# A change to a kernel

A Trainium2 kernel in raw Bass. Each change is traced through the code before it is run; then its result is given, and at the end why.

## The inputs

From the reference program:

~~~python
kernel_name = 'mk_decoder_preln_d1_seqx_r8_756cb6'
~~~

The reference program's inputs, by name, type and shape:

~~~text
x: float32 [4, 256, 256]
ctx_1024: float32 [4, 256, 128]
L0_attn_Wq: float32 [256, 2048]
L0_attn_Wk: float32 [256, 2048]
L0_attn_Wv: float32 [256, 2048]
L0_attn_Wb: float32 [256, 16]
L0_attn_bb: float32 [16]
L0_attn_Wg: float32 [256, 2048]
L0_attn_Wo: float32 [2048, 256]
L0_attn_qconv_w: float32 [2048, 4]
L0_attn_qconv_b: float32 [2048]
L0_attn_kconv_w: float32 [2048, 4]
L0_attn_kconv_b: float32 [2048]
L0_attn_qn_w: float32 [128]
L0_attn_qn_b: float32 [128]
L0_attn_kn_w: float32 [128]
L0_attn_kn_b: float32 [128]
L0_xattn_Wq: float32 [128, 128]
L0_xattn_bq: float32 [128]
L0_xattn_Wk: float32 [128, 128]
L0_xattn_bk: float32 [128]
L0_ffn_gate_weight: float32 [16, 256]
L0_ffn_e_score_correction_bias: float32 [16]
L0_ffn_gate_w: float32 [16, 128, 256]
L0_ffn_up_w: float32 [16, 128, 256]
L0_ffn_down_w: float32 [16, 256, 128]
L0_ffn_sh_gate_w: float32 [256, 256]
L0_ffn_sh_up_w: float32 [256, 256]
L0_ffn_sh_down_w: float32 [256, 256]
~~~

## The kernel

This version passes the check below. Parts that the changes do not touch are left out, as marked.

~~~python
import math
from contextlib import ExitStack
import concourse.bass as bass
from concourse import mybir
F32 = mybir.dt.float32
F32R = mybir.dt.float32r
I32 = mybir.dt.int32
ALU = mybir.AluOpType
ACT = mybir.ActivationFunctionType
AX = mybir.AxisListType
P = 128
B, L, D = 4, 256, 256
T = B * L
TT = T // P
KT = D // P
N = 512
NCH = T // N
BPC = N // L
H = 16
G = 4
NG = H // G
NP = H // 2
PW = 2 * P
RT = TT * 16
# ... lines 25 to 27 left out
E_ROUTED, E_SHARED = 16, 2
E_ALL = E_ROUTED + E_SHARED
# ... lines 30 to 37 left out
def c_values(g, k):
    n = G * g + k if isinstance(g, int) else None
    if n is not None and n < 2:
        return 2 + 8 * n
    return g * (C_HEAD * G) + (C_HEAD * k - 2)
def c_project(g, k):
    last = isinstance(g, int) and G * g + k == H - 1
    return c_values(g, k) + (0 if last else 2)
def c_scores(g, k):
    first = isinstance(g, int) and G * g + k < 2
# ... lines 48 to 59 left out
    def __init__(self, eng, sem, body=0):
        self.eng, self.sem, self.n, self.g, self.body = eng, sem, 0, 0, body
# ... lines 62 to 73 left out
def decoder_layer(nc, x_in, ctx_in, xw_in, xb_in, wb_in, bb_in, w_in, prm_in, wv_in, wo_in,
# ... lines 75 to 78 left out
    with ctx:
        def sb(name, cols, dt=F32, parts=P):
            return ctx.enter_context(nc.sbuf_tensor(name, [parts, cols], dt))
        def sem(name):
            return ctx.enter_context(nc.semaphore(name))
# ... lines 84 to 86 left out
        xT_hi = sb("xT_hi", KT * T, F32R)
        xT_lo = sb("xT_lo", KT * T, F32R)
# ... lines 89 to 91 left out
        w_raw = sb("w_raw", 2 * 3 * D)
        w_hi = sb("w_hi", 2 * 3 * D, F32R)
        w_lo = sb("w_lo", 2 * 3 * D, F32R)
        prm = sb("prm", G * 2 * PRM)
        wv_raw = sb("wv_raw", 2 * KT * PW)
        wv_hi = sb("wv_hi", 2 * KT * PW, F32R)
        wv_lo = sb("wv_lo", 2 * KT * PW, F32R)
        wo_raw = sb("wo_raw", 2 * D)
        wo_hi = sb("wo_hi", 2 * 2 * D, F32R)
        wo_lo = sb("wo_lo", 2 * 2 * D, F32R)
# ... lines 102 to 108 left out
        gate = sb("gate", G * T)
# ... lines 110 to 112 left out
        gated_hi = sb("gated_hi", G * T, F32R)
        gated_lo = sb("gated_lo", G * T, F32R)
# ... lines 115 to 140 left out
        more, same, before, tile_start = (raw[:, i * RT:(i + 1) * RT] for i in range(4))
        top8 = raw[:, 4 * RT:4 * RT + 8 * TT]
        rw_hi, rw_lo = wv_hi[:, 0:KT * H], wv_lo[:, 0:KT * H]
        routeT = gate[0:E_ROUTED, T:2 * T]
        scoreT = gate[0:E_ROUTED, 2 * T:3 * T]
# ... lines 146 to 154 stand in the diff
        p_acc = bank[2:6]
        mix_acc = bank[6:8] + bank[4:6]
        energy = (bank[0], bank[1], bank[0], bank[6])
# ... lines 158 to 161 left out
        ld_w = [sem(f"ld_w{i}") for i in range(2)]
        ld_prm = [sem(f"ld_prm{i}") for i in range(G)]
        ld_wv = [sem(f"ld_wv{i}") for i in range(2)]
        ld_route = [sem(f"ld_route{i}") for i in range(2)]
        a_full, a_copied, gate_drained = sem("a_full"), sem("a_copied"), sem("gate_drained")
        t_full, t_drained = sem("t_full"), sem("t_drained")
        c_full, c_drained = sem("c_full"), sem("c_drained")
        w_hi_ready, w_lo_ready = sem("w_hi_ready"), sem("w_lo_ready")
        wv_hi_ready, wv_lo_ready = sem("wv_hi_ready"), sem("wv_lo_ready")
        down_hi_ready, down_lo_ready = sem("down_hi_ready"), sem("down_lo_ready")
        wo_hi_ready, wo_lo_ready = sem("wo_hi_ready"), sem("wo_lo_ready")
        gated_hi_ready, gated_lo_ready = sem("gated_hi_ready"), sem("gated_lo_ready")
        p_full, p_added = sem("p_full"), sem("p_added")
# ... lines 175 to 184 left out
        x_mix_full, x_mixed = sem("x_mix_full"), sem("x_mixed")
        b_full, b_ready, b_tok_full, b_tok_ready = (
            sem("b_full"), sem("b_ready"), sem("b_tok_full"), sem("b_tok_ready"))
        b_lo_ready, r_lo_ready = sem("b_lo_ready"), sem("r_lo_ready")
        obet_ready, dmask_ready = sem("obet_ready"), sem("dmask_ready")
# ... lines 190 to 196 stand in the diff
        y_full, y_added = sem("y_full"), sem("y_added")
        block = ctx.enter_context(nc.Block())
        @block.sync
        def _(sp):
            for c in range(NCH):
                sp.dma_start(x[:, c * T:(c + 1) * T], x_in[:, c * T:(c + 1) * T]).then_inc(ld_x[c], 16)
            sp.dma_start(xw, xw_in).then_inc(ld["ctx"], 16)
            sp.dma_start(ctxT, ctx_in).then_inc(ld["ctx"], 16)
            sp.dma_start(xb[:, :], xb_in).then_inc(ld["ctx"], 16)
            sp.dma_start(ident[:, :], ident_in).then_inc(ld["const"], 16)
            sp.dma_start(wb, wb_in).then_inc(ld["beta"], 16)
            sp.dma_start(bb, bb_in).then_inc(ld["beta"], 16)
            def load_weights(g, k):
                s = k % 2
                if not (isinstance(g, int) and G * g + k < 2):
                    sp.wait_ge(w_hi_ready, units(g, k, 1, -1))
                    sp.wait_ge(w_lo_ready, units(g, k, 1, -1))
                n = G * g + k
                sp.dma_start(w_raw[:, s * 3 * D:(s + 1) * 3 * D],
                             w_in[bass.ds(n, 1), :, :].rearrange("a p c -> (a p) c")).then_inc(ld_w[s], 16)
            def load_params(g, k):
                s = k % G
                if not (isinstance(g, int) and G * g + k < G):
                    sp.wait_ge(t_drained, units(g, k - G + 1, 8))
# ... lines 221 to 223 left out
            def load_obet(g, k):
                if not (isinstance(g, int) and G * g + k < 1):
                    sp.wait_ge(decay_ready, units(g, k, 1))
# ... lines 227 to 232 left out
            def load_projection(pair):
                if not (isinstance(pair, int) and pair == 0):
                    sp.wait_ge(wo_lo_ready, pair)
# ... lines 236 to 243 left out
            sp.dma_start(tie[:, :], tie_in).then_inc(ld["tie"], 16)
            sp.wait_ge(obet_ready, 2)
            sp.dma_start(obet_rows, obetT).then_inc(ld["obet_rows"], 16)
            sp.wait_ge(ld["obet_rows"], 16)
            load_obet(0, 0)
            def step(g, k):
                n = G * g + k if isinstance(g, int) else None
                if n is None or n + 2 < H:
                    load_params(g, k + 2)
                if k % 2 == 0:
                    if n is None or n + 2 < H:
                        if n != 0:
                            sp.wait_ge(wv_lo_ready, g * 2 + k // 2)
                        load_values(g * 2 + (k // 2 + 1), (k // 2 + 1) % 2)
                    load_projection(g * 2 + k // 2)
                load_weights(g, k + 3)
                if n is None or n + 1 < H:
                    load_obet(g, k + 1)
            step(0, 0)
            step(0, 1)
            for g in range(NG - 1):
                for k in (2, 3):
                    step(g, k)
                for k in (0, 1):
                    step(g + 1, k)
            for k in (2, 3):
                step(NG - 1, k)
            def load_expert(n, s):
# ... lines 272 to 298 stand in the diff
            sp.wait_ge(ld["out"], 16 * (TT // 2))
        @block.gpsimd
        def _(pool):
            def split_low(g, k):
                s = k % 2
                pool.wait_ge(w_hi_ready, units(g, k, 1, 1))
                if not (isinstance(g, int) and G * g + k < 2):
                    pool.wait_ge(a_full, units(g, k - 1, 6))
                w = slice(s * 3 * D, (s + 1) * 3 * D)
                nc.gpsimd.tensor_tensor(w_lo[:, w], w_raw[:, w], w_hi[:, w].bitcast(F32),
                                        ALU.subtract).then_inc(w_lo_ready, 1)
            def low_values(pair, s):
                w = slice(s * N, (s + 1) * N)
                pool.wait_ge(wv_hi_ready, pair + 1)
                nc.gpsimd.tensor_tensor(wv_lo[:, w], wv_raw[:, w], wv_hi[:, w].bitcast(F32),
                                        ALU.subtract).then_inc(wv_lo_ready, 1)
# ... lines 315 to 320 left out
            def gated_low(g, k, c):
                cc = slice(k % G * T + c * N, k % G * T + (c + 1) * N)
                pool.wait_ge(gated_hi_ready, units(g, k, NCH, c + 1))
                nc.gpsimd.tensor_tensor(gated_lo[:, cc], gated[:, c * N:(c + 1) * N], gated_hi[:, cc].bitcast(F32),
                                        ALU.subtract).then_inc(gated_lo_ready, 1)
            def low_projection(pair, s):
                w = slice(s * 2 * D, (s + 1) * 2 * D)
                pool.wait_ge(wo_hi_ready, pair + 1)
                nc.gpsimd.tensor_tensor(wo_lo[:, w], wo_raw[:, :], wo_hi[:, w].bitcast(F32),
                                        ALU.subtract).then_inc(wo_lo_ready, 1)
# ... lines 331 to 343 left out
            def step(g, k):
                pool.wait_ge(rstd_ready, units(g, k, 1, 1))
                if has(g, k - 1):
                    gated_low(*head(g, k - 1), 0)
                if has(g, k + 1):
                    last_tap(*head(g, k + 1), (1,))
                    last_tap(*head(g, k + 1), (2,))
                low_shared(g, k)
                if has(g, k + 1):
                    last_tap(*head(g, k + 1), (3,))
                if has(g, k - 1):
                    gated_low(*head(g, k - 1), 1)
                if has(g, k + 2):
                    last_tap(*head(g, k + 2), (0,))
                if has(g, k + 1):
                    split_low(*head(g, k + 3))
            step(0, 0)
            step(0, 1)
            for g in range(NG - 1):
                for k in (2, 3):
                    step(g, k)
                for k in (0, 1):
                    step(g + 1, k)
            for k in (2, 3):
                step(NG - 1, k)
            def gate_up_low(n, s):
                w = slice(s * 3 * D, s * 3 * D + 2 * D)
                pool.wait_ge(w_hi_ready, n + H)
                nc.gpsimd.tensor_tensor(w_lo[:, w], w_raw[:, w], w_hi[:, w].bitcast(F32),
# ... lines 373 to 410 stand in the diff
                act.wait_ge(ln_rstd, NCH * i + c + 1)
                for t in (G * c, G * c + 1):
                    nc.scalar.activation(x_norm[:, t * D:(t + 1) * D], x[:, t * D:(t + 1) * D],
                                         ACT.Identity, scale=rstd[:, t:t + 1],
                                         bias=nmr[:, t:t + 1]).then_inc(ln_norm_act, 1)
            def half_out(i, c, dst):
                for kt in range(KT):
                    act.wait_ge(ln_full, (NCH * i + c) * KT + kt + 1)
                    nc.scalar.activation(dst[:, kt * T + c * N:kt * T + (c + 1) * N],
                                         bank[2 * c + kt][:, :], ACT.Copy).then_inc(ln_out, 1)
# ... lines 421 to 425 left out
            nc.scalar.activation(wb_hi, wb, ACT.Copy).then_inc(small_split, 1)
            def high(g, k):
                s = k % 2
                w = slice(s * 3 * D, (s + 1) * 3 * D)
                act.wait_ge(ld_w[s], uses(g, k, 2) * 16)
                if not (isinstance(g, int) and G * g + k < 2):
                    act.wait_ge(a_full, units(g, k - 1, 6))
                nc.scalar.activation(w_hi[:, w], w_raw[:, w], ACT.Copy).then_inc(w_hi_ready, 1)
            def high_values(g, k):
# ... lines 435 to 437 left out
                if not (isinstance(g, int) and G * g + k < 2):
                    act.wait_ge(c_full, c_values(g, k - 2) + 2)
                nc.scalar.activation(wv_hi[:, w], wv_raw[:, w], ACT.Copy).then_inc(wv_hi_ready, 1)
# ... lines 441 to 453 left out
            def gates(g, k, some):
                if isinstance(g, int) and G * g + k == 1:
                    act.wait_ge(ld["obet_rows"], 16)
                for c in some:
                    act.wait_ge(a_full, units(g, k, 6, 4 + c + 1))
                    if not (isinstance(g, int) and G * g + k < G - 1):
                        act.wait_ge(c_full, c_scores(g, k - G + 1) + B)
                    nc.scalar.activation(gate[:, (k % G) * T + c * N:(k % G) * T + (c + 1) * N],
                                         a_ring[c % 2][:, :], ACT.Silu).then_inc(gate_drained, 1)
            def silu(g, k, some):
                for u in some:
                    act.wait_ge(conv_done, units(g, k, 4, u + 1))
                    c = conv_of[k % 2][:, u * N:(u + 1) * N]
                    nc.scalar.activation(c, c, ACT.Silu).then_inc(silu_done, 1)
# ... lines 468 to 478 left out
            def affine(g, k, some):
                for u in some:
                    o = (k % G) * 2 * PRM + (u // NCH) * PRM + TAPS + 1
                    act.wait_ge(t_full, units(g, k, 8, 4 + u + 1))
                    if not (isinstance(g, int) and G * g + k < 1):
                        act.wait_ge(c_full, c_scores(g, k - 1) + B)
                    nc.scalar.activation(qk[:, u * N:(u + 1) * N], t_ring[u][:, :], ACT.Identity,
                                         scale=prm[:, o:o + 1], bias=prm[:, o + 1:o + 2]).then_inc(t_drained, 1)
            def gated_high(g, k, c):
                cc = slice(k % G * T + c * N, k % G * T + (c + 1) * N)
                act.wait_ge(c_drained, c_outputs(g, k) + (c + 1))
                nc.scalar.activation(gated_hi[:, cc], gated[:, c * N:(c + 1) * N],
                                     ACT.Copy).then_inc(gated_hi_ready, 1)
            def high_projection(pair, s):
                w = slice(s * 2 * D, (s + 1) * 2 * D)
                act.wait_ge(ld["wo"], pair * 16 + 16)
                nc.scalar.activation(wo_hi[:, w], wo_raw[:, :], ACT.Copy).then_inc(wo_hi_ready, 1)
            high(0, 0)
            act.wait_ge(ld_wv[0], 16)
            nc.scalar.activation(wv_hi[:, 0:N], wv_raw[:, 0:N], ACT.Copy).then_inc(wv_hi_ready, 1)
# ... lines 499 to 533 left out
            def context_att(half):
                for i, u in enumerate(att_units[2 * half:2 * half + 2], 2 * half):
                    act.wait_ge(x_attT_full, i + 1)
                    nc.scalar.activation(attT[:, u * N:(u + 1) * N], bank[i % 2][:, :],
                                         ACT.Copy).then_inc(x_attT_ready, 1)
# ... lines 539 to 542 left out
            def step(g, k):
                shared_high(g, k)
                normalise(g, k, (0,))
                normalise(g, k, (1,))
                normalise(g, k, (2,))
                normalise(g, k, (3,))
                affine(g, k, (0,))
                if has(g, k + 1):
                    gates(*head(g, k + 1), (0,))
                affine(g, k, (1,))
                if has(g, k + 1):
                    silu(*head(g, k + 1), (1,))
                    gates(*head(g, k + 1), (1,))
                affine(g, k, (2,))
                affine(g, k, (3,))
                if has(g, k + 1):
                    silu(*head(g, k + 1), (2,))
                    silu(*head(g, k + 1), (3,))
                if has(g, k + 2):
                    first_taps(*head(g, k + 2), (0,))
                if has(g, k - 1):
                    gated_high(*head(g, k - 1), 1)
                if has(g, k + 2):
                    first_taps(*head(g, k + 2), (1,))
                if has(g, k + 1):
                    high(*head(g, k + 3))
                if has(g, k + 2):
                    silu(*head(g, k + 2), (0,))
                    first_taps(*head(g, k + 2), (2,))
                    first_taps(*head(g, k + 2), (3,))
                if has(g, k + 1):
                    gated_high(g, k, 0)
            step(0, 0)
            step(0, 1)
            for g in range(NG - 1):
                for k in (2, 3):
                    step(g, k)
                for k in (0, 1):
                    step(g + 1, k)
            step(NG - 1, 2)
            g, k = NG - 1, 3
            shared_high(g, k)
            normalise(g, k, range(2 * NCH))
# ... lines 586 to 615 stand in the diff
            context_exp((4, 5))
            context_att(0)
            half_norm(1, 0)
# ... lines 619 to 660 stand in the diff
            def norm_factors(tiles, width, first=0):
                st = stats[:, 6 * first:6 * (first + tiles)].rearrange("p (t s) -> p s t", s=6)
                me, m2e, mo, m2o = st[:, 1, :], st[:, 2, :], st[:, 4, :], st[:, 5, :]
                c = slice(first, first + tiles)
                dif = steps.did(nc.vector.tensor_tensor(s_dif[:, c], me, mo, ALU.subtract))
                nc.vector.tensor_tensor(s_var[:, c], m2e, m2o, ALU.add)
                steps.after(dif)
                a = steps.did(nc.vector.scalar_tensor_tensor(
                    out=s_t[:, c], in0=s_dif[:, c], scalar=width / 4.0, in1=s_dif[:, c],
                    op0=ALU.mult, op1=ALU.mult))
# ... lines 671 to 712 left out
            def half_low(i, c):
                for kt in range(KT):
                    cc = slice(kt * T + c * N, kt * T + (c + 1) * N)
                    dve.wait_ge(ln_out, (NCH * i + c) * KT + kt + 1)
                    nc.vector.tensor_tensor(xT_lo[:, cc], bank[2 * c + kt][:, :], xT_hi[:, cc].bitcast(F32),
                                            ALU.subtract).then_inc(ln_split, 1)
# ... lines 719 to 737 left out
            nc.vector.tensor_tensor(wb_lo, wb, wb_hi.bitcast(F32), ALU.subtract).then_inc(b_lo_ready, 1)
# ... lines 739 to 832 left out
            def step(g, k):
                head_factors(g, k)
                if has(g, k - 1):
                    gated_out(*head(g, k - 1), 1)
                if has(g, k + 1):
                    scale_unit(g, k, 0)
                    taps(*head(g, k + 1), 2)
                    taps(*head(g, k + 1), 3)
                    scale_unit(g, k, 1)
                head_decay(g, k)
                if has(g, k - 2):
                    add_unit(g, k, 0)
                if has(g, k + 1):
                    head_stats(*head(g, k + 1), (0,))
                if has(g, k - 2):
                    add_unit(g, k, 1)
                if has(g, k + 1):
                    head_stats(*head(g, k + 1), (1,))
                decayed(g, k, (0,))
                decayed(g, k, (1,))
                if has(g, k + 1):
                    head_stats(*head(g, k + 1), (2,))
                decayed(g, k, (2,))
                if has(g, k + 2):
                    taps(*head(g, k + 2), 0)
                decayed(g, k, (3,))
                if has(g, k + 1):
                    head_stats(*head(g, k + 1), (3,))
                if has(g, k + 2):
                    taps(*head(g, k + 2), 1)
                gated_out(g, k, 0)
# ... lines 864 to 899 left out
            add_half(1, p_full, p_acc, p_added)
# ... lines 901 to 903 left out
            nc.vector.tensor_tensor(rw_lo, rw, rw_hi.bitcast(F32), ALU.subtract).then_inc(r_lo_ready, 1)
            add_half(0, x_mix_full, mix_acc, x_mixed)
            norm_half(2, 0)
            add_half(1, x_mix_full, mix_acc, x_mixed)
# ... lines 908 to 927 stand in the diff
            def spread(ap, n):
                return ap.unsqueeze(2).broadcast_to([P, TT, n])
            def op(*instructions):
# ... lines 931 to 937 stand in the diff
            op(nc.vector.tensor_tensor(by_tile(choice), by_tile(score),
                                       rb.unsqueeze(1).broadcast_to([P, TT, E_ROUTED]), ALU.add))
# ... lines 940 to 956 left out
               nc.vector.tensor_tensor(s4, other, own, ALU.is_equal))
            op(nc.vector.tensor_tensor(s4, s4, lower, ALU.mult))
# ... lines 959 to 972 stand in the diff
            op(ins)
            least = spread(by_tile(top8)[:, :, TOP_K - 1], E_ROUTED)
            op(nc.vector.tensor_tensor(by_tile(more), by_tile(masked), least, ALU.is_gt),
               nc.vector.tensor_tensor(by_tile(same), by_tile(masked), least, ALU.is_equal))
# ... lines 977 to 988 stand in the diff
            op(nc.vector.tensor_scalar(dn, dn, 1e-20, None, ALU.add))
            op(nc.vector.reciprocal(dn, dn))
# ... lines 991 to 1000 stand in the diff
                nc.vector.tensor_tensor(xs, y_acc[u][:, :], xs, ALU.add).then_inc(y_added, 1)
        @block.tensor
        def _(pe):
            def mm(o, l, r, start, stop):
                return nc.tensor.matmul(o, l, r, start=start, stop=stop)
            def mm3(o, l_hi, l_lo, r_hi, r_lo, start, stop, loose=False):
                nc.tensor.matmul(o, l_hi, r_lo, start=start, stop=False, skip_group_check=loose)
                nc.tensor.matmul(o, l_lo, r_hi, start=False, stop=False, skip_group_check=loose)
                return nc.tensor.matmul(o, l_hi, r_hi, start=False, stop=stop, skip_group_check=loose)
# ... lines 1010 to 1030 left out
            def energies(b):
# ... lines 1032 to 1035 left out
                else:
                    pe.wait_ge(c_drained, c_outputs(NG - 1, G - 1) + 1)
# ... lines 1038 to 1070 left out
            def xs_(t_, kt, a, b):
                return t_[:, kt * T + a:kt * T + b]
            def values_of(at, s, units, split, first=0):
                pe.wait_ge(wv_lo_ready, split)
                for i, u in enumerate(units, first):
# ... lines 1076 to 1084 left out
                    ins.then_inc(c_full, 1)
# ... lines 1086 to 1153 left out
            def project_last(h, u):
# ... lines 1155 to 1161 left out
                for j in range(2):
# ... lines 1163 to 1165 left out
                    if h == 0:
                        mm3(o, gated_hi[:, gt], gated_lo[:, gt], wo_hi[:, w], wo_lo[:, w], j == 0, False,
                            loose=True)
# ... lines 1169 to 1190 left out
            def step(g, k):
                if has(g, k + 1):
                    values_unit(g, k, 0)
                    values_unit(g, k, 1)
                to_features(g, k, (0,))
                if has(g, k - 2):
                    project_out(g, k, (0,))
                to_features(g, k, (1,))
                if has(g, k + 1):
                    project_in(*head(g, k + 1), 2, (0,))
                if has(g, k - 2):
                    project_out(g, k, (1,))
                to_features(g, k, (2,))
                if has(g, k + 1):
                    project_in(*head(g, k + 1), 2, (1,))
                to_features(g, k, (3,))
                if has(g, k + 1):
                    to_tokens(*head(g, k + 1), (0,))
                if has(g, k + 2):
                    project_in(*head(g, k + 2), 0, (0,))
                if has(g, k + 1):
                    to_tokens(*head(g, k + 1), (1,))
                scores(g, k, (0,))
                scores(g, k, (1,))
                if has(g, k + 1):
                    to_tokens(*head(g, k + 1), (2,))
                scores(g, k, (2,))
                if has(g, k + 2):
                    project_in(*head(g, k + 2), 0, (1,))
                scores(g, k, (3,))
                if has(g, k + 1):
                    to_tokens(*head(g, k + 1), (3,))
                outputs(g, k, (0,))
                if has(g, k + 2):
                    project_in(*head(g, k + 2), 1, (0,))
                    project_in(*head(g, k + 2), 1, (1,))
                outputs(g, k, (1,))
# ... lines 1228 to 1274 left out
            def router_logits(c):
                pe.wait_ge(r_lo_ready, 1)
                for kt in range(KT):
                    w = slice(kt * H, (kt + 1) * H)
                    ins = mm3(bank[4 + c][0:E_ROUTED, :], rw_hi[:, w], rw_lo[:, w],
# ... lines 1280 to 1347 stand in the diff
    from concourse.bass_utils import run_bass_kernel_spmd
    a = {k: np.asarray(v) for k, v in inputs.items()}
    def tiles(w):
# ... lines 1351 to 1364 left out
    def up(w):
# ... lines 1366 to 1394 left out
~~~

## The check

Each version is built for the chip and then run in the instruction-level simulator with its race detector on. The run must end, and the outputs must be finite and agree with the reference within bounds. A version can fail by a data race, a semaphore race, a deadlock, NaN or inf, wrong values, a read of memory that it has not written, or a refusal by the build. The simulator fills memory that was never written with NaN and refuses most reads of bytes that still belong to an earlier tile.

## Change 1, to the kernel above

~~~diff
--- before.py
+++ after.py
@@ -146,9 +146,18 @@
         wbc = tap0[:, :]
         silu_g = tok
         prod = conv
-        act_w = gate
-        act_hi, act_lo = gated_hi[:, 0:T], gated_lo[:, 0:T]
+        act_hi, act_lo = gated_hi[:, 0:2 * T], gated_lo[:, 0:2 * T]
         wb_hi, wb_lo = act_hi[:, 0:KT * H], act_lo[:, 0:KT * H]
+        def two(n, c):
+            return slice(n % 2 * T + c * N, n % 2 * T + (c + 1) * N)
+        def weighted(n, c):
+            if n <= E_SHARED:
+                return prod[:, two(n, c)]
+            o = n % 2 * 3 * T + c * N
+            return gate[:, o:o + N]
+        def early(n):
+            return (wv_hi[:, 64:64 + 3 * D], wv_lo[:, 64:64 + 3 * D]) if n == 3 else (
+                wo_hi[:, 0:3 * D], wo_lo[:, 0:3 * D])
         bank = [ctx.enter_context(nc.psum_tensor(f"bank{i}", [P, N], F32)) for i in range(8)]
         a_ring, t_ring, c_ring = bank[0:2], bank[2:6], bank[6:8]
         e_ring, y_acc = bank[0:4], bank[4:8]
@@ -190,7 +199,6 @@
         r_full, r_score = sem("r_full"), sem("r_score")
         r_tok_full, r_tok_ready = sem("r_tok_full"), sem("r_tok_ready")
         r_ready, r_tr_full, r_tr_ready = sem("r_ready"), sem("r_tr_full"), sem("r_tr_ready")
-        ones_ready = sem("ones_ready")
         e_full, g_silu, u_prod = sem("e_full"), sem("g_silu"), sem("u_prod")
         e_weighted, e_hi, e_lo = sem("e_weighted"), sem("e_hi"), sem("e_lo")
         e_down = sem("e_down")
@@ -272,27 +280,31 @@
                 m = n + (H - 1)
                 sp.dma_start(w_raw[:, s * 3 * D:(s + 1) * 3 * D],
                              w_in[bass.ds(m, 1), :, :].rearrange("a p c -> (a p) c")).then_inc(ld_w[s], 16)
-            def expert_split(n):
-                sp.wait_ge(down_lo_ready, n - E_SHARED)
             sp.wait_ge(decay_ready, H)
             sp.dma_start(rw, rw_in).then_inc(ld["router"], 16)
             sp.dma_start(rb, rb_in.broadcast_to([P, E_ROUTED])).then_inc(ld["router"], 16)
             sp.wait_ge(w_lo_ready, H + 2)
             load_expert(4, 1)
+            for n in (5, 6):
+                sp.wait_ge(w_lo_ready, n - 2 + H)
+                load_expert(n, 1 - n % 2)
             sp.wait_ge(r_tr_ready, NCH)
             sp.dma_start(route_rows, routeT).then_inc(ld["route_rows"], 16)
             sp.wait_ge(ld["route_rows"], 16)
-            def load_route(e, s, before):
-                sp.wait_ge(e_weighted, before)
+            def load_route(e, s):
+                if not (isinstance(e, int) and e < 2):
+                    sp.wait_ge(e_weighted, e * NCH - NCH)
                 sp.dma_start(wbc[:, s * T:(s + 1) * T],
                              route_rows[bass.ds(e, 1), :].broadcast_to([P, T])).then_inc(ld_route[s], 16)
             for s in range(2):
-                load_route(s, s, NCH * (s + 1))
-            with sp.Fori(0, E_ROUTED // 2 - 1) as r:
+                load_route(s, s)
+            with sp.Fori(0, E_ROUTED // 2 - 2) as r:
                 for s in range(2):
-                    expert_split(r * 2 + (3 + s))
-                    load_expert(r * 2 + (5 + s), s)
-                    load_route(r * 2 + (2 + s), s, r * (2 * NCH) + NCH * (3 + s))
+                    sp.wait_ge(down_lo_ready, r * 2 + (s + 1))
+                    load_expert(r * 2 + (7 + s), s)
+                    load_route(r * 2 + (2 + s), s)
+            for s in range(2):
+                load_route(E_ROUTED - 2 + s, s)
             for u in range(TT // 2):
                 sp.wait_ge(y_added, u + 1)
                 sp.dma_start(out[:, u * N:(u + 1) * N], x[:, u * N:(u + 1) * N]).then_inc(ld["out"], 16)
@@ -373,38 +385,46 @@
                                         ALU.subtract).then_inc(w_lo_ready, 1)
             def down_low(n, s):
                 w = slice(s * 3 * D + 2 * D, (s + 1) * 3 * D)
-                pool.wait_ge(down_hi_ready, n - E_SHARED)
+                pool.wait_ge(down_hi_ready, n - 4)
                 nc.gpsimd.tensor_tensor(w_lo[:, w], w_raw[:, w], w_hi[:, w].bitcast(F32),
                                         ALU.subtract).then_inc(down_lo_ready, 1)
-            def weigh(n, s, first):
-                for c in range(NCH):
-                    pool.wait_ge(u_prod, (n - 1) * NCH + c + 1)
-                    if not first:
-                        pool.wait_ge(e_hi, (n - 2) * NCH + c + 1)
-                        pool.wait_ge(e_lo, (n - 2) * NCH + c + 1)
-                    cc = slice(c * N, (c + 1) * N)
-                    nc.gpsimd.tensor_tensor(act_w[:, cc], prod[:, cc], wbc[:, s * T + c * N:s * T + (c + 1) * N],
-                                            ALU.mult).then_inc(e_weighted, 1)
-            pool.wait_ge(p_added, TT // 2)
-            nc.gpsimd.memset(wbc, 1.0).then_inc(ones_ready, 1)
-            pool.wait_ge(ones_ready, 1)
-            weigh(1, 0, True)
-            gate_up_low(3, 0)
-            weigh(2, 1, False)
-            gate_up_low(4, 1)
-            down_low(3, 0)
-            def step(n, s, left=2):
-                pool.wait_ge(ld_route[s], (n - 1 - s) * 8)
-                weigh(n, s, False)
-                if left > 1:
-                    gate_up_low(n + 2, s)
-                if left > 0:
-                    down_low(n + 1, 1 - s)
-            with pool.Fori(0, E_ROUTED // 2 - 1) as r:
+            def early_low(n):
+                hi, lo = early(n)
+                s = 1 - n % 2
+                pool.wait_ge(w_hi_ready, n + H)
+                nc.gpsimd.tensor_tensor(lo, w_raw[:, s * 3 * D:(s + 1) * 3 * D], hi.bitcast(F32),
+                                        ALU.subtract).then_inc(w_lo_ready, 1)
+            def weigh(n, m, s, c):
+                pool.wait_ge(u_prod, n * NCH + (c + 1 - NCH))
+                if not (isinstance(n, int) and n < 5):
+                    pool.wait_ge(e_hi, n * NCH + (c + 1 - 3 * NCH))
+                    pool.wait_ge(e_lo, n * NCH + (c + 1 - 3 * NCH))
+                nc.gpsimd.tensor_tensor(weighted(m, c), prod[:, two(m, c)],
+                                        wbc[:, s * T + c * N:s * T + (c + 1) * N],
+                                        ALU.mult).then_inc(e_weighted, 1)
+            pool.wait_ge(x_mixed, 1)
+            early_low(3)
+            early_low(4)
+            pool.wait_ge(r_ready, 1)
+            gate_up_low(5, 0)
+            gate_up_low(6, 1)
+            def step(n, m, s, up=True, down=True):
+                pool.wait_ge(ld_route[s], n * 8 - (1 + s) * 8)
+                weigh(n, m, s, 0)
+                if up:
+                    gate_up_low(n + 1, 1 - s)
+                weigh(n, m, s, 1)
+                if down:
+                    down_low(n, s)
+            step(3, 3, 0, False, False)
+            step(4, 4, 1, False, False)
+            step(5, 5, 0, False)
+            step(6, 6, 1)
+            with pool.Fori(0, E_ROUTED // 2 - 3) as r:
                 for s in range(2):
-                    step(r * 2 + (3 + s), s)
-            step(E_ALL - 1, 0, 1)
-            step(E_ALL, 1, 0)
+                    step(r * 2 + (7 + s), 7 + s, s)
+            step(E_ALL - 1, E_ALL - 1, 0)
+            step(E_ALL, E_ALL, 1, False)
         @block.scalar
         def _(act):
             def half_norm(i, c):
@@ -586,30 +606,41 @@
             affine(g, k, range(2 * NCH))
             gated_high(g, k - 1, 1)
             context_exp(range(G))
+            def early_high(n):
+                hi, _ = early(n)
+                s = 1 - n % 2
+                act.wait_ge(ld_w[s], n * 8 + (8 * (H - 1 - s) + 16))
+                if n == 3:
+                    act.wait_ge(c_full, c_values(NG - 1, 2) + 2)
+                else:
+                    act.wait_ge(p_full, TT // 2)
+                nc.scalar.activation(hi, w_raw[:, s * 3 * D:(s + 1) * 3 * D], ACT.Copy).then_inc(w_hi_ready, 1)
             def gate_up_high(n, s):
                 act.wait_ge(ld_w[s], n * 8 + (8 * (H - 1 - s) + 16))
-                act.wait_ge(e_full, n * 4 - 8)
+                if isinstance(n, int) and n < 7:
+                    act.wait_ge(e_full, (n - 4) * 4)
+                else:
+                    act.wait_ge(e_full, n * 4 - 8)
                 w = slice(s * 3 * D, s * 3 * D + 2 * D)
                 nc.scalar.activation(w_hi[:, w], w_raw[:, w], ACT.Copy).then_inc(w_hi_ready, 1)
             def down_high(n, s):
-                act.wait_ge(ld_w[s], n * 8 + (8 * (H - 1 - s) + 16))
                 act.wait_ge(e_down, n - 2)
                 w = slice(s * 3 * D + 2 * D, (s + 1) * 3 * D)
                 nc.scalar.activation(w_hi[:, w], w_raw[:, w], ACT.Copy).then_inc(down_hi_ready, 1)
-            def gate_silu(n, first, chunks=range(NCH)):
+            def gate_silu(n, m, chunks=range(NCH)):
                 for c in chunks:
-                    act.wait_ge(e_full, (n - 1) * 4 + 2 * c + 1)
-                    if not first:
-                        act.wait_ge(u_prod, (n - 2) * NCH + c + 1)
-                    cc = slice(c * N, (c + 1) * N)
-                    nc.scalar.activation(silu_g[:, cc], e_ring[2 * c][:, :], ACT.Silu).then_inc(g_silu, 1)
-            def act_high(n, first):
-                for c in range(NCH):
-                    act.wait_ge(e_weighted, (n - 1) * NCH + c + 1)
-                    if not first:
-                        act.wait_ge(e_down, n - 1)
-                    cc = slice(c * N, (c + 1) * N)
-                    nc.scalar.activation(act_hi[:, cc], act_w[:, cc], ACT.Copy).then_inc(e_hi, 1)
+                    act.wait_ge(e_full, n * 4 + (2 * c - 3))
+                    if not (isinstance(n, int) and n < 3):
+                        act.wait_ge(u_prod, n * NCH + (c + 1 - 3 * NCH))
+                    nc.scalar.activation(silu_g[:, two(m, c)], e_ring[2 * c][:, :], ACT.Silu).then_inc(g_silu, 1)
+            def act_high(n, m, chunks=range(NCH)):
+                for c in chunks:
+                    if m <= E_SHARED:
+                        act.wait_ge(u_prod, (n - 1) * NCH + c + 1)
+                    else:
+                        act.wait_ge(e_weighted, n * NCH + (c + 1 - 3 * NCH))
+                        act.wait_ge(e_down, n - 2)
+                    nc.scalar.activation(act_hi[:, two(m, c)], weighted(m, c), ACT.Copy).then_inc(e_hi, 1)
             act.wait_ge(ld["router"], 32)
             nc.scalar.activation(rw_hi, rw, ACT.Copy).then_inc(small_split, 1)
             context_soft(0)
@@ -619,42 +650,54 @@
             context_exp((6, 7))
             half_out(1, 0, xT)
             context_soft(1)
+            early_high(3)
+            early_high(4)
             context_att(1)
             half_norm(1, 1)
             half_out(1, 1, xT)
             for c in range(NCH):
                 half_norm(2, c)
                 half_out(2, c, xT_hi)
-            for c in range(NCH):
+            def router_scores(c):
                 act.wait_ge(r_full, c + 1)
                 nc.scalar.activation(scoreT[:, c * N:(c + 1) * N], bank[4 + c][0:E_ROUTED, :],
                                      ACT.Sigmoid).then_inc(r_score, 1)
-            gate_silu(1, True, (0,))
+            router_scores(0)
+            gate_silu(1, 1, (0,))
+            router_scores(1)
             act.wait_ge(r_tok_full, 1)
             nc.scalar.activation(score, bank[4][:, 0:TT * E_ROUTED], ACT.Copy).then_inc(r_tok_ready, 1)
-            gate_silu(1, True, (1,))
-            gate_up_high(3, 0)
-            act_high(1, True)
-            gate_silu(2, False)
-            gate_up_high(4, 1)
-            act_high(2, False)
-            down_high(3, 0)
+            gate_silu(1, 1, (1,))
+            act_high(1, 1, (0,))
+            gate_silu(2, 2, (0,))
+            act_high(1, 1, (1,))
+            gate_silu(2, 2, (1,))
+            act_high(2, 2)
+            gate_silu(3, 3)
+            gate_up_high(5, 0)
+            gate_up_high(6, 1)
             for c in range(NCH):
                 act.wait_ge(r_tr_full, c + 1)
                 nc.scalar.activation(routeT[:, c * N:(c + 1) * N], e_ring[2 + c][0:E_ROUTED, :],
                                      ACT.Copy).then_inc(r_tr_ready, 1)
-            def step(n, s, left=2):
-                gate_silu(n, False)
-                if left > 1:
-                    gate_up_high(n + 2, s)
-                act_high(n, False)
-                if left > 0:
-                    down_high(n + 1, 1 - s)
-            with act.Fori(0, E_ROUTED // 2 - 1) as r:
+            def step(n, m, s, up=True):
+                gate_silu(n, m)
+                if up:
+                    gate_up_high(n + 1, 1 - s)
+                act_high(n, m)
+                down_high(n, s)
+            gate_silu(4, 4)
+            act_high(3, 3)
+            gate_silu(5, 5)
+            act_high(4, 4)
+            act_high(5, 5)
+            down_high(5, 0)
+            step(6, 6, 1)
+            with act.Fori(0, E_ROUTED // 2 - 3) as r:
                 for s in range(2):
-                    step(r * 2 + (3 + s), s)
-            step(E_ALL - 1, 0, 1)
-            step(E_ALL, 1, 0)
+                    step(r * 2 + (7 + s), 7 + s, s)
+            step(E_ALL - 1, E_ALL - 1, 0)
+            step(E_ALL, E_ALL, 1, False)
         @block.vector
         def _(dve):
             steps = Steps(dve, dve_step, body=G * 15)
@@ -908,20 +951,22 @@
             half_low(2, 0)
             norm_half(2, 1)
             half_low(2, 1)
-            def u_times(n, first=False, chunks=range(NCH)):
+            def u_times(n, m, chunks=range(NCH)):
                 for c in chunks:
-                    dve.wait_ge(e_full, (n - 1) * 4 + 2 * c + 2)
-                    dve.wait_ge(g_silu, (n - 1) * NCH + c + 1)
-                    if not first:
-                        dve.wait_ge(e_weighted, (n - 2) * NCH + c + 1)
-                    cc = slice(c * N, (c + 1) * N)
-                    nc.vector.tensor_tensor(prod[:, cc], e_ring[2 * c + 1][:, :], silu_g[:, cc],
+                    dve.wait_ge(e_full, n * 4 + (2 * c - 2))
+                    dve.wait_ge(g_silu, n * NCH + (c + 1 - NCH))
+                    if not (isinstance(n, int) and n < 5):
+                        dve.wait_ge(e_weighted, n * NCH + (c + 1 - 5 * NCH))
+                    elif n > E_SHARED:
+                        dve.wait_ge(e_hi, (n - 3) * NCH + c + 1)
+                        dve.wait_ge(e_lo, (n - 3) * NCH + c + 1)
+                    nc.vector.tensor_tensor(prod[:, two(m, c)], e_ring[2 * c + 1][:, :], silu_g[:, two(m, c)],
                                             ALU.mult).then_inc(u_prod, 1)
-            def act_low(n):
-                for c in range(NCH):
-                    dve.wait_ge(e_hi, (n - 1) * NCH + c + 1)
-                    cc = slice(c * N, (c + 1) * N)
-                    nc.vector.tensor_tensor(act_lo[:, cc], act_w[:, cc], act_hi[:, cc].bitcast(F32),
+            def act_low(n, m, chunks=range(NCH)):
+                for c in chunks:
+                    dve.wait_ge(e_hi, n * NCH + (c + 1 - NCH))
+                    nc.vector.tensor_tensor(act_lo[:, two(m, c)], weighted(m, c),
+                                            act_hi[:, two(m, c)].bitcast(F32),
                                             ALU.subtract).then_inc(e_lo, 1)
             def by_tile(ap):
                 return ap.rearrange("p (t e) -> p t e", t=TT)
@@ -931,7 +976,7 @@
                 steps.after(steps.did(instructions[-1]))
             op(nc.vector.memset(tile_start, 1.0))
             nc.vector.memset(by_tile(tile_start)[:, :, 0:1], 0.0)
-            u_times(1, True, (0,))
+            u_times(1, 1, (0,))
             dve.wait_ge(r_tok_ready, 1)
             dve.wait_ge(ld["router"], 32)
             dve.wait_ge(ld["tie"], 16)
@@ -959,14 +1004,14 @@
             op(nc.vector.tensor_tensor(m4, m4, s4, ALU.add))
             op(nc.vector.tensor_reduce(by_tile(gmask), m4, op=ALU.add, axis=AX.X))
             op(nc.vector.tensor_scalar(gmask, gmask, TOPK_GROUP - 0.5, None, ALU.is_lt))
-            u_times(1, True, (1,))
+            u_times(1, 1, (1,))
             gm4 = gmask.unsqueeze(2).broadcast_to([P, TT * EG, EPG])
             k4 = masked.rearrange("p (q e) -> p q e", e=EPG)
             op(nc.vector.tensor_tensor(k4, choice.rearrange("p (q e) -> p q e", e=EPG), gm4, ALU.mult))
             op(nc.vector.tensor_scalar(gmask, gmask, -VERY_NEGATIVE, VERY_NEGATIVE, ALU.mult, ALU.add))
             op(nc.vector.tensor_tensor(k4, k4, gm4, ALU.add))
-            act_low(1)
-            u_times(2, chunks=(0,))
+            u_times(2, 2, (0,))
+            act_low(1, 1)
             for t in range(TT):
                 ins = nc.vector.max(out=top8[:, t * 8:(t + 1) * 8],
                                     in_=masked[:, t * E_ROUTED:(t + 1) * E_ROUTED])
@@ -977,12 +1022,12 @@
             above = gpair[:, 0:TT]
             op(nc.vector.tensor_reduce(above, by_tile(more), op=ALU.add, axis=AX.X),
                nc.vector.tensor_tensor_scan(before, tile_start, same, 0.0, ALU.mult, ALU.add))
-            u_times(2, chunks=(1,))
+            u_times(2, 2, (1,))
             op(nc.vector.tensor_tensor(by_tile(before), by_tile(before), spread(above, E_ROUTED), ALU.add))
             op(nc.vector.tensor_scalar(before, before, TOP_K + 0.5, None, ALU.is_lt))
             op(nc.vector.tensor_tensor(same, same, before, ALU.mult))
             op(nc.vector.tensor_tensor(same, same, more, ALU.add))
-            act_low(2)
+            act_low(2, 2)
             op(nc.vector.tensor_tensor(weight, same, score, ALU.mult))
             dn = denom[:, 0:TT]
             op(nc.vector.tensor_reduce(dn, by_tile(weight), op=ALU.add, axis=AX.X))
@@ -991,10 +1036,18 @@
             op(nc.vector.tensor_scalar(dn, dn, ROUTED_SCALE, None, ALU.mult))
             nc.vector.tensor_tensor(by_tile(weight), by_tile(weight), spread(dn, E_ROUTED),
                                     ALU.mult).then_inc(r_ready, 1)
-            with dve.Fori(0, E_ROUTED // 2) as r:
+            u_times(3, 3)
+            u_times(4, 4)
+            act_low(3, 3)
+            u_times(5, 5)
+            act_low(4, 4)
+            act_low(5, 5)
+            u_times(6, 6)
+            act_low(6, 6)
+            with dve.Fori(0, E_ROUTED // 2 - 2) as r:
                 for s in range(2):
-                    u_times(r * 2 + (3 + s))
-                    act_low(r * 2 + (3 + s))
+                    u_times(r * 2 + (7 + s), 7 + s)
+                    act_low(r * 2 + (7 + s), 7 + s)
             for u in range(TT // 2):
                 dve.wait_ge(y_full, u + 1)
                 xs = x[:, u * N:(u + 1) * N]
@@ -1280,68 +1333,79 @@
                               xs_(xT_hi, kt, c * N, (c + 1) * N), xs_(xT_lo, kt, c * N, (c + 1) * N),
                               kt == 0, kt == KT - 1)
                 ins.then_inc(r_full, 1)
-            def gate_up(n, s, first=False, chunks=range(NCH)):
+            def gate_up(n, s, parts=((0, 0), (0, 1), (1, 0), (1, 1))):
                 pe.wait_ge(w_lo_ready, n + H)
+                hi, lo = w_hi[:, s * 3 * D:(s + 1) * 3 * D], w_lo[:, s * 3 * D:(s + 1) * 3 * D]
+                if isinstance(n, int) and n in (3, 4):
+                    hi, lo = early(n)
+                for c, j in parts:
+                    if not (isinstance(n, int) and n == 1):
+                        pe.wait_ge(g_silu if j == 0 else u_prod, n * NCH + (c + 1 - 2 * NCH))
+                    for kt in range(KT):
+                        o = j * D + kt * P
+                        ins = mm3(e_ring[2 * c + j][:, :], hi[:, o:o + P], lo[:, o:o + P],
+                                  xs_(xT_hi, kt, c * N, (c + 1) * N), xs_(xT_lo, kt, c * N, (c + 1) * N),
+                                  kt == 0, kt == KT - 1)
+                    ins.then_inc(e_full, 1)
+            def down(n, m, s, chunks=range(NCH)):
+                hi, lo = w_hi[:, s * 3 * D:(s + 1) * 3 * D], w_lo[:, s * 3 * D:(s + 1) * 3 * D]
+                if m in (3, 4):
+                    hi, lo = early(m)
+                elif m > 4:
+                    pe.wait_ge(down_lo_ready, n - 4)
+                o = 2 * D
                 for c in chunks:
-                    for j in range(2):
-                        if not first:
-                            pe.wait_ge(g_silu if j == 0 else u_prod, (n - 2) * NCH + c + 1)
-                        for kt in range(KT):
-                            o = s * 3 * D + j * D + kt * P
-                            ins = mm3(e_ring[2 * c + j][:, :], w_hi[:, o:o + P], w_lo[:, o:o + P],
-                                      xs_(xT_hi, kt, c * N, (c + 1) * N), xs_(xT_lo, kt, c * N, (c + 1) * N),
-                                      kt == 0, kt == KT - 1)
-                        ins.then_inc(e_full, 1)
-            def down(n, s, first, last):
-                if not (isinstance(n, int) and n <= E_SHARED):
-                    pe.wait_ge(down_lo_ready, n - E_SHARED)
-                o = s * 3 * D + 2 * D
-                for t in range(TT):
-                    if t % G == 0:
-                        pe.wait_ge(e_lo, (n - 1) * NCH + t // G + 1)
-                    tt = slice(t * P, (t + 1) * P)
-                    ins = mm3(y_acc[t // 2][:, (t % 2) * D:(t % 2 + 1) * D], act_hi[:, tt], act_lo[:, tt],
-                              w_hi[:, o:o + D], w_lo[:, o:o + D], first and t % 2 == 0, last, loose=True)
-                    if last and t % 2:
-                        ins.then_inc(y_full, 1)
-                if not last:
-                    ins.then_inc(e_down, 1)
+                    pe.wait_ge(e_lo, n * NCH + (c + 1 - NCH))
+                    for t in range(G * c, G * (c + 1)):
+                        tt = slice(m % 2 * T + t * P, m % 2 * T + (t + 1) * P)
+                        ins = mm3(y_acc[t // 2][:, (t % 2) * D:(t % 2 + 1) * D], act_hi[:, tt], act_lo[:, tt],
+                                  hi[:, o:o + D], lo[:, o:o + D], m == 1 and t % 2 == 0, m == E_ALL, loose=True)
+                        if m == E_ALL and t % 2:
+                            ins.then_inc(y_full, 1)
+                    if m < E_ALL and c == NCH - 1:
+                        ins.then_inc(e_down, 1)
             half_transpose(2, 0)
             pe.wait_ge(ln_split, KT * NCH + KT)
             router_logits(0)
-            gate_up(1, 0, True, (0,))
+            gate_up(1, 0, ((0, 0),))
             half_transpose(2, 1)
+            gate_up(1, 0, ((0, 1),))
             pe.wait_ge(ln_split, 2 * KT * NCH)
             router_logits(1)
-            gate_up(1, 0, True, (1,))
+            gate_up(1, 0, ((1, 0),))
             pe.wait_ge(r_score, NCH)
             for t in range(TT):
                 ins = nc.tensor.transpose(bank[4][:, t * E_ROUTED:(t + 1) * E_ROUTED],
                                           scoreT[:, t * P:(t + 1) * P], ident[0:E_ROUTED, 0:E_ROUTED])
             ins.then_inc(r_tok_full, 1)
+            gate_up(1, 0, ((1, 1),))
             gate_up(2, 1)
             pe.wait_ge(r_tok_ready, 1)
-            down(1, 0, True, False)
-            gate_up(3, 0, chunks=(0,))
-            down(2, 1, False, False)
+            down(1, 1, 0)
+            gate_up(3, 0)
+            down(2, 2, 1, (0,))
             pe.wait_ge(r_ready, 1)
-            pe.wait_ge(g_silu, 2 * NCH)
-            pe.wait_ge(u_prod, 2 * NCH)
+            pe.wait_ge(g_silu, 3 * NCH)
+            pe.wait_ge(u_prod, 3 * NCH)
             for c in range(NCH):
                 for j in range(G):
                     t = c * G + j
                     ins = nc.tensor.transpose(e_ring[2 + c][0:E_ROUTED, j * P:(j + 1) * P],
                                               weight[:, t * E_ROUTED:(t + 1) * E_ROUTED], ident[:, :])
                 ins.then_inc(r_tr_full, 1)
+            down(2, 2, 1, (1,))
             pe.wait_ge(r_tr_ready, NCH)
-            gate_up(3, 0, chunks=(1,))
             gate_up(4, 1)
-            down(3, 0, False, False)
-            with pe.Fori(0, E_ROUTED // 2 - 1) as r:
+            gate_up(5, 0)
+            down(3, 3, 0)
+            gate_up(6, 1)
+            down(4, 4, 1)
+            with pe.Fori(0, E_ROUTED // 2 - 2) as r:
                 for s in range(2):
-                    gate_up(r * 2 + (5 + s), s)
-                    down(r * 2 + (4 + s), 1 - s, False, False)
-            down(E_ALL, 1, False, True)
+                    gate_up(r * 2 + (7 + s), s)
+                    down(r * 2 + (5 + s), 5 + s, s)
+            down(E_ALL - 1, E_ALL - 1, 0)
+            down(E_ALL, E_ALL, 1)
 def kernel(**inputs):
     import numpy as np
     import concourse.bacc as bacc
~~~

### Trace

1. The hunks, in order.
- Line 146: `act_w` goes. `act_hi`/`act_lo` grow to 2T. New names are `two` (parity slots in `prod`, `silu_g`, `act_hi`), `weighted` (`prod` or `gate`) and `early` (`wv_hi`/`wv_lo` columns 64:832, `wo_hi`/`wo_lo` columns 0:768).
- Line 190: `ones_ready` goes.
- SP: experts 5 and 6 load early, and the loop becomes 6 trips loading experts 7..18 and routes 2..13, with routes 14 and 15 after it.
- Pool: the memset goes; `early_low`, per-chunk `weigh` and a new `step` with a peeled start come in.
- ACT: `early_high`, new waits, and steps peeled to expert 6.
- DVE: `u_times` and `act_low` on parity slots, peeled to 6.
- PE: `gate_up` by parts, `down` by chunks, a new schedule, a 6-trip loop and two tail downs.

2. Aliases. T=1024 and D=256. `early(3)` spans 64..832 of `wv_hi`, which has 2*2*256 = 1024 columns, so it is clear of `rw_hi` at 0..32. `early(4)` spans 0..768 of 1024. `weighted` for odd n starts at 3T and for even n at 0, so `routeT` (T:2T) and `scoreT` (2T:3T) stay outside. The widths of `conv` and `tok` are left out, though `conv_of[k % 2][:, u * N:(u + 1) * N]` implies slots of 2T.

3. Does expert 3's split overwrite weights still in use? `early_high(3)` waits `c_full >= c_values(NG-1, 2) + 2`, the count after step 14's two value units. Those are the last, since `values_unit` needs `has(g, k + 1)`. `early_high(4)` waits `p_full` at 4, the last attention projection. Whether context lines also use those buffers is not printed. The printed uses close.

4. Early loads. `load_weights(g, k+3)` brings w_in rows up to 18, which is expert 3. `load_expert(4, 1)` waits `w_lo_ready` 18. Expert 5 goes to slot 0 after `w_lo_ready` 19, which is `early_low(3)`; expert 6 goes to slot 1 after 20. `early_high(3)` waits `ld_w[0]` at 24+120+16 = 160, the tenth load on that slot; `gate_up_high(5)` waits 176, the eleventh. Pool's `early_low(3)` needs `w_hi_ready` 19 and `x_mixed` 1, neither of which depends on the new SP loads. No cycle here.

5. Expert weights in `w_hi`. `gate_up_high(5)` waits `e_full` 4, the end of `gate_up(1)`, the previous reader of slot 0. `gate_up_high(6)` waits 8. `down_high(5)` waits `e_down` 3, past `down(1)`. All three are ordered.

6. PSUM around the router. `gate_up(1)` part (0,0) writes bank 0 after `ln_split` covers half 0. Parts (1,0) and (1,1) follow the wait for `2 * KT * NCH`. The route transposes into banks 2 and 3 wait `g_silu` 6 and `u_prod` 6, so expert 3's outputs there have been read. `gate_up(4)` follows `r_tr_ready` 2. These close.

7. Parity slots on DVE. `u_times(3, 3)` rewrites `prod` slot 1 and waits `e_hi` and `e_lo` at 1 and 2, the two readers of expert 1. `u_times(5, 5)` waits `e_weighted` at 10+c+1-10 = 1 and 2, Pool's reads of expert 3. `act_high(3, 3)` waits `e_down` 1 before reusing `act_hi` slot 1. Good.

8. Route buffer slots. Can `load_route(2, 0)` overwrite `wbc` slot 0 too soon? It waits `e_weighted >= 2*2-2 = 2`. The counter now counts only routed experts, so 2 means both chunks of expert 3. Routes 14 and 15 wait 26 and 28. No overwrite. What remains is when these loads get issued.

9. Pool's demand. `pool.wait_ge(ld_route[s], n * 8 - (1 + s) * 8)`:
- `step(3, 3, 0, False, False)`: `ld_route[0]` at 16, route 0.
- `step(4, 4, 1, False, False)`: `ld_route[1]` at 16, route 1.
- `step(5, 5, 0, False)`: `ld_route[0]` at 32, route 2.
- `step(6, 6, 1)`: `ld_route[1]` at 32, route 3.

Steps 3 and 4 have `down=False`. Step 5 has `up=False` and `down=True`, and its `down_low(5, 0)` stands after the `ld_route` wait and both `weigh` calls.

10. SP's supply. Before the loop, `load_route(s, s)` raises both semaphores to 16. Trip r=0, s=0 begins with `sp.wait_ge(down_lo_ready, r * 2 + (s + 1))`, value 1, and only then issues `load_expert(7, 0)` and `load_route(2, 0)`. Question: who takes `down_lo_ready` to 1? Its printed increment is in `down_low`, called first for n=5; `down_low`'s own `pool.wait_ge(down_hi_ready, n - 4)` gives 1 there, agreeing that expert 5 is the first count. Experts 1 and 2 are split whole under `w_lo_ready`. The passing code's `n - E_SHARED` likewise has expert 3 as count 1, so no hidden earlier increments exist for that numbering to hold.

11. The cycle. SP stands at `down_lo_ready >= 1` and has not issued route 2. Pool stands in step 5 at `ld_route[0] >= 32`, where the value is 16. `down_low(5, 0)` is later in Pool's stream; the Trainium skill describes GPSIMD as per-core strict FIFO, so it cannot pass the stalled step. SP likewise sits at its wait. Could another queue supply route 2? `ld_route` is raised only inside `load_route`, on SP. Before the change, `down_low(3, 0)` stood ahead of the loop and each step ran `down_low(n + 1, ...)`, so SP received its count one expert ahead of the route it was to load. That lead is gone.

12. The other engines follow. ACT's `act_high(5, 5)` waits `e_weighted` 5, but Pool stopped at 4. DVE's `act_low(5, 5)` waits `e_hi` at 9. PE's `down(5)` in its first trip waits `down_lo_ready` 1. ACT never reaches `down_high(5, 0)` either, as it stands after `act_high(5, 5)`. No timing can break this.

13. Weighing. The SP–Pool cycle through `down_lo_ready` 1 and `ld_route[0]` 32 is certain on every schedule and comes before any output is stored. The accesses traced before that point are ordered by printed waits; a clash with context scratch on unprinted lines is only possible. The forecast is a hang in Pool's step for expert 5.

Verdict before the run: it deadlocks (chance of passing: 3 in 100).

### Result

The version deadlocked.

~~~text
DeadlockException: Deadlock detected!
simulate(): machine quiescent with 7 timeline(s) still parked — deadlock:
  Core 0: PL waits for SP, SP waits for PL.
  The program has branches, so an instruction said to be still to come may never run.
  Core 0: PL is stuck at I-596 (EventSemaphore, just before kernel.py:402): ld_route0 (Sem120) is 16 and must be >= 32. SP I-247 (DMACopy, kernel.py:297) would add 16, but comes 4 instructions after I-7851, where SP is stuck; 1 more instruction would add to it.
  Core 0: SP is stuck at I-7851 (FusedRegOps, just before kernel.py:281): down_lo_ready (Sem134) is 0 and must be >= 1. PL I-604 (TensorTensor, kernel.py:389) would add 1, but comes 5 instructions after I-596, where PL is stuck; 5 more instructions would add to it.
  Core 0: PE is stuck at I-7873 (FusedRegOps, just before kernel.py:1060): w_lo_ready (Sem130) is 22 and must be >= 23. PL I-611 (TensorTensor, kernel.py:384) would add 1, but comes 9 instructions after I-596, where PL is stuck; 3 more instructions would add to it.
  Core 0: DVE is stuck at I-4341 (TensorTensor, kernel.py:968): e_hi (Sem185) is 8 and must be >= 9. ACT I-2245 (Activation, kernel.py:643) would add 1, but comes 1 instruction after I-2244, where ACT is stuck; 11 more instructions would add to it.
  Core 0: ACT is stuck at I-2244 (EventSemaphore, just before kernel.py:643): e_weighted (Sem184) is 4 and must be >= 5. PL I-598 (TensorTensor, kernel.py:402) would add 1, but comes 2 instructions after I-596, where PL is stuck; 11 more instructions would add to it.
~~~

## Trying a fix

Steps 10 and 11 found it: Pool's ld_route0 is 16 where route 2 must make it 32, and SP's down_lo_ready is 0 where expert 5 must make it 1. The route depends only on e_weighted, so it should be issued before that wait.

~~~diff
--- before.py
+++ after.py
@@ -301,7 +301,7 @@
             with sp.Fori(0, E_ROUTED // 2 - 2) as r:
                 for s in range(2):
+                    load_route(r * 2 + (2 + s), s)
                     sp.wait_ge(down_lo_ready, r * 2 + (s + 1))
                     load_expert(r * 2 + (7 + s), s)
-                    load_route(r * 2 + (2 + s), s)
             for s in range(2):
                 load_route(E_ROUTED - 2 + s, s)
~~~

Route 2 now needs only e_weighted 2, which Pool reached; expert 5 can then raise down_lo_ready to 1. Route 3 follows that count, before expert 6 needs it, and later trips keep this order. Load counts and the guards on wbc and w_raw are unchanged. The steady loops run for the first time, so a hidden race there, or one on left-out lines, is the remaining risk; the traced waits make a pass likely. Chance of passing: 87 in 100.

The patched version passed the check.

The pass confirms that issuing the route ahead of the wait cures the fault; nothing ran on a chip. No extra order is added: each `down_lo_ready` count already implies the moved `e_weighted` wait, so the expert load waits for no count that it did not already wait for. By the printed waits, peeling routes 2 and 3 before the loop, with the loop then loading routes 4 to 15, would also do; that was not run. "The steady loops run for the first time" is too wide: SP and PE had already entered theirs.

## Why change 1 failed

The deciding rule comes from the code: two queues hang when each one's later increment is the only one that meets the other's earlier wait. Before the change, `down_low(3, 0)` stood ahead of Pool's loop and needed no routed weight, so SP's first count never depended on the route behind it.

A chip would hang too, since the cycle holds whatever the timing; the Trainium skill's page on debugging hangs lists unsatisfiable semaphore waits as a cause.

The trace in hindsight. Steps 9 to 11 decided it.

Step 11's "one expert ahead" is too short: in the passing code count 1, for expert 3, released route 2, for expert 5, so the lead was two experts.

Step 12 misplaces PE's stop: "PE's `down(5)` in its first trip waits `down_lo_ready` 1". That wait is in the code, but PE does not reach it. In that trip `gate_up(r * 2 + (7 + s), s)` comes first, and PE parks there at `w_lo_ready` 23 = 7 + 16, with 22 reached. Its ACT and DVE stops are right.

Step 2's widths and step 3's value counts rested partly on left-out lines. Step 13's doubt about context scratch is not borne out: the patched version passes, and its patch moves only the route load.

To carry over. When a software-pipelined loop is re-peeled so that the producer of a release moves to a later step, list for the first trip and for a steady one which increments precede each engine's waits, and check that a load the producer needs is not issued behind the wait for that producer.
